# A change to a kernel

A Trainium2 kernel in raw Bass. Each change is traced through the code before it is run; then its result is given, and at the end why.

## The inputs

From the reference program:

~~~python
kernel_name = 'mk_conv_seq_d2_conv_nchw256_r2_78722a'
~~~

The reference program's inputs, by name, type and shape:

~~~text
x: float32 [16, 128, 32, 32]
L0_conv_ln1_g: float32 [128]
L0_conv_ln1_b: float32 [128]
L0_conv_qkv_w: float32 [384, 128]
L0_conv_qkv_b: float32 [384]
L0_conv_proj_w: float32 [128, 128]
L0_conv_proj_b: float32 [128]
L0_conv_rpb_table: float32 [225, 8]
L0_conv_ln2_g: float32 [128]
L0_conv_ln2_b: float32 [128]
L0_conv_w1: float32 [512, 128]
L0_conv_b1: float32 [512]
L0_conv_w2: float32 [128, 512]
L0_conv_b2: float32 [128]
L0_conv_rpi: int32 [64, 64]
L1_conv_in_w: float32 [128, 128, 1, 1]
L1_conv_in_b: float32 [128]
L1_conv_out_w: float32 [128, 128, 1, 1]
L1_conv_out_b: float32 [128]
L1_conv_dilh_w: float32 [128, 1, 1, 7]
L1_conv_dilv_w: float32 [128, 1, 7, 1]
L1_conv_pyr_w: float32 [4, 32, 4, 3, 3]
L1_conv_pyr_b: float32 [4, 32]
L1_conv_fuse_w: float32 [128, 1, 1, 1]
L1_conv_fuse_b: float32 [128]
L1_conv_dw11_w: float32 [128, 1, 1, 1]
L1_conv_dw11_b: float32 [128]
L1_conv_cr_w: float32 [3, 128, 1, 3, 3]
L1_conv_cr_b: float32 [3, 128]
L1_conv_batt_w1: float32 [16, 128, 1, 1]
L1_conv_batt_b1: float32 [16]
L1_conv_batt_w2: float32 [5, 16, 1, 1]
L1_conv_batt_b2: float32 [5]
L1_conv_conv_w: float32 [128, 128, 1, 1]
L1_conv_conv_b: float32 [128]
L1_conv_fac_w: float32 [128, 128, 1, 1]
L1_conv_fac_b: float32 [128]
L1_conv_fgm_w1: float32 [128, 128, 1, 1]
L1_conv_fgm_b1: float32 [128]
L1_conv_fgm_w2: float32 [128, 128, 1, 1]
L1_conv_fgm_b2: float32 [128]
L1_conv_fgm_alpha: float32 [128, 1, 1]
L1_conv_fgm_beta: float32 [128, 1, 1]
L1_conv_fgm_boost: float32 [128, 1, 1]
L1_conv_vis_w: float32 [1, 128, 3, 3]
L1_conv_vis_b: float32 [1]
L1_conv_base_weights: float32 [5]
~~~

## The kernel

This version passes the check below. Parts that the changes do not touch are left out, as marked.

~~~python
from contextlib import ExitStack
import numpy as np
import concourse.bass as bass
from concourse import mybir
F32 = mybir.dt.float32
I32 = mybir.dt.int32
ALU = mybir.AluOpType
ACT = mybir.ActivationFunctionType
AX = mybir.AxisListType
IMAGES, C, SIDE = 16, 128, 32
TOK = SIDE * SIDE
P = 128
CH = TOK // P
HALF = TOK // 2
WS, HEADS = 8, 8
WT = WS * WS
HD = C // HEADS
# ... lines 18 to 23 stand in the diff
DILS = (1, 6, 12, 20)
S1 = SIDE + 2
GRID1 = S1 * S1
GIVEN = {0: (22, 3), 1: (28, 2)}
AXIS_DIL, AXIS_TAPS = 11, 7
REL = (2 * WS - 1) ** 2
BATT = C // 8
ROUTES = 5
def layout(*entries):
    at, where = 0, {}
    for name, width in entries:
        where[name] = (at, width)
        at += width
    return where, at
COLS, NCOLS = layout(
    ("ln1_g", 1), ("ln1_b", 1), ("q_b", 1), ("k_b", 1), ("v_b", 1), ("ln2_g", 1), ("ln2_b", 1),
    ("b1", FC), ("b2", 1), ("in_b", 1), ("out_b", 1), ("fac_b", 1), ("conv_b", 1),
    ("fuse_w", 1), ("fuse_b", 1), ("pyr_b", 1), ("given_w", 1), ("given_pyr_b", 1), ("given_b", 1), ("vis_b", 1),
    ("batt_b1", 1), ("dilh", AXIS_TAPS), ("dilv", AXIS_TAPS), ("mixw", ROUTES * 10), ("cr_b2", 1))
ROWS, NROWS = layout(("proj_b", C), ("fgm_b1", C), ("fgm_b2", C), ("boost", C), ("batt_b2", ROUTES),
                     ("base", ROUTES))
MATS, NMATS = layout(
    ("qkv", 3 * C), ("proj", C), ("w1", FF), ("w2", FF), ("in", C), ("out", C), ("fac", C),
    ("conv", C), ("fgm1", C), ("fgm2", C), ("vis", 32), ("batt1", BATT), ("batt2", ROUTES),
# ... lines 48 to 54 stand in the diff
    cos, sin = np.cos(ang), np.sin(ang)
    pack = np.zeros((n, n))
    pack[:, 0], pack[:, 1] = 1, cos[:, 16]
    pack[:, 2::2], pack[:, 3::2] = cos[:, 1:16], -sin[:, 1:16]
    unpack = np.zeros((n, n))
    unpack[0], unpack[1] = 1, cos[16]
    unpack[2::2], unpack[3::2] = 2 * cos[1:16], -2 * sin[1:16]
    unpack /= n
    full = np.block([[cos, -sin], [sin, cos]])
    inv = np.block([[cos, sin], [-sin, cos]]) / n
    def diag(*blocks):
        size = sum(len(b) for b in blocks)
        out, at = np.zeros((size, size)), 0
# ... lines 68 to 71 left out
    inv_odd = np.concatenate([-inv[n:], inv[:n]])
    unpack_odd = np.zeros((n, n))
    unpack_odd[2::2], unpack_odd[3::2] = -unpack[3::2], unpack[2::2]
    c = np.zeros((P, NCONS))
    def put(name, value):
        at, width = CONS[name]
        c[:, at:at + width] = value
    put("ident", np.eye(P))
    put("dft_h", diag(pack, pack, pack, pack))
    put("dft_w0", diag(pack, pack, full))
    put("dft_w", diag(full, full))
    put("even0", 0.5 * diag(unpack, unpack, inv))
    put("even", 0.5 * diag(inv, inv))
    put("odd0", 0.5 * diag(unpack_odd, unpack_odd, inv_odd))
    put("odd", 0.5 * diag(inv_odd, inv_odd))
    put("idft_h", diag(unpack, unpack, unpack, unpack))
    freq = np.minimum(np.arange(n), n - np.arange(n)) / n
    packed_k = np.array([0, 16] + [k for k in range(1, 16) for _ in range(2)])
    high = np.zeros((CH, 2, 2, n))
    for g in range(CH):
        for s in range(2):
            for r in range(2):
                kh = 2 * g + s
                kw = np.arange(n)
                if kh == 0:
                    kh, kw = 16 * r, packed_k
# ... lines 98 to 104 stand in the diff
        def sb(name, *free, dt=F32):
            return ctx.enter_context(nc.sbuf_tensor(name, [P, *free], dt))
        def sem(name):
            return ctx.enter_context(nc.semaphore(name))
        cons_sb, cols_sb, mats_sb = sb("cons_sb", NCONS), sb("cols_sb", NCOLS), sb("mats_sb", NMATS)
        rows_sb = sb("rows_sb", NROWS)
        def con(name):
            at, width = CONS[name]
            return cons_sb[:, at:at + width]
        def col(name, k=0):
            return cols_sb[:, COLS[name][0] + k:COLS[name][0] + k + 1]
        def row(name):
# ... lines 117 to 121 left out
        ident = con("ident")
# ... lines 123 to 133 left out
        rel_bias = sb("rel_bias", HEADS * WT)
        boost = sb("boost", CH, C)
        base = sb("base", ROUTES)
        half_vis_b = sb("half_vis_b", 1)
        dc_b2 = sb("dc_b2", P)
        tiny = sb("tiny", 8)
        x_in = sb("x_in", TOK)
        xw = sb("xw", TOK)
        attn_out = sb("attn_out", TOK)
        nC1 = attn_out
        x1T = sb("x1T", CH, C)
        resT = sb("resT", CH, C)
        nT = sb("nT", CH, C)
        nC = sb("nC", TOK)
        qC, kC = sb("qC", TOK), sb("kC", TOK)
# ... lines 149 to 155 stand in the diff
        shift1, shift2 = sb("shift1", CH), sb("shift2", CH)
# ... lines 157 to 163 stand in the diff
        hv, py = sb("hv", SIDE, SIDE), sb("py", SIDE, SIDE)
        pyr_given = sb("pyr_given", SIDE - GIVEN[0][0] + 1, S1)
        pyr_stack = sb("pyr_stack", 4, GRID1)
        pyr_grid = pyr_stack.rearrange("p j (h w) -> p j h w", w=S1)
        xs = sb("xs", TOK)
        fft = sb("fft", 6, TOK)
        fa, fb, fc, fd, xe, xo = (fft[:, k] for k in range(6))
        PARTS = 17 * SIDE
        w1_scaled, w2_scaled = sb("w1_scaled", C), sb("w2_scaled", C)
        hidden = fft[:, 2:6]
        relu = fb
        edge = sb("edge", SIDE, SIDE)
# ... lines 176 to 191 left out
        bank = [ctx.enter_context(nc.psum_tensor(f"bank{i}", [P, HALF], F32)) for i in range(8)]
# ... lines 193 to 204 left out
        onehot_ready = sem("onehot_ready")
# ... lines 206 to 222 left out
        q_ps = sem("q_ps")
        k_ps = sem("k_ps")
        q_sb = sem("q_sb")
        k_sb = sem("k_sb")
        kh_dma = sem("kh_dma")
        v_ps = sem("v_ps")
        v_sb = sem("v_sb")
        s_ps = sem("s_ps")
        s_biased = sem("s_biased")
        s_sub = sem("s_sub")
        s_exp = sem("s_exp")
        o_scaled = sem("o_scaled")
# ... lines 235 to 240 stand in the diff
        ln2_std = sem("ln2_std")
        ln2_inv = sem("ln2_inv")
        n2T_sb = sem("n2T_sb")
        n2T_ps = sem("n2T_ps")
        n2C_sb = sem("n2C_sb")
        up_ps = sem("up_ps")
        up_sb = sem("up_sb")
        down_ps = sem("down_ps")
        xm_sb = sem("xm_sb")
        in_ps = sem("in_ps")
        act_sb = sem("act_sb")
        abs_sb = sem("abs_sb")
# ... lines 253 to 332 left out
        def _(sp):
# ... lines 334 to 336 left out
            sp.dma_start(rows_sb[:], rows.broadcast_to([P, NROWS])).then_inc(loaded, 16)
            sp.dma_start(x_in[:], x[0]).then_inc(x_loaded, 16)
            index = k_heads_flat[:, 0:WT * WT].bitcast(I32)
            low, high = slice(0, WT * WT // 2), slice(WT * WT // 2, WT * WT)
            sp.dma_start(index[:, low], rel_index[:, low].broadcast_to([P, WT * WT // 2])).then_inc(index_low, 16)
            sp.dma_start(index[:, high], rel_index[:, high].broadcast_to([P, WT * WT // 2])).then_inc(index_high, 16)
# ... lines 343 to 383 left out
            def spread_keys(i):
                sp.wait_ge(k_sb, 2 * i + 2)
                for h in range(HEADS):
                    part = slice(HD * h, HD * h + HD)
# ... lines 388 to 397 left out
            def convolutions(n, late):
                spread_edge(n)
                if late is not None:
# ... lines 401 to 417 left out
        def _(pe):
            def turn4(dst, src, k):
                for c in range(4):
                    at = (4 * k + c) * P
                    last = pe.transpose(dst[:, c * P:(c + 1) * P], src[:, at:at + P], ident)
                return last
            def multiply4(dst, src, k, weights, first=None):
                for c in range(4):
                    at = (4 * k + c) * P
                    rhs = first if first is not None and at == 0 else weights
                    last = pe.matmul(dst[:, c * P:(c + 1) * P], src[:, at:at + P], rhs, start=True, stop=True)
# ... lines 429 to 436 left out
            def key_products(i, k, b):
                pe.wait_ge(nC_sb, 2 * i + k + 1)
                pe.matmul(bank[b][:], w_qkv[:, C:2 * C], nC1[:, HALF * k:HALF * k + HALF],
                          start=True, stop=True).then_inc(k_ps, 1)
            def query_products(i, k, b):
                pe.wait_ge(nC_sb, 2 * i + k + 1)
                pe.matmul(bank[b][:], w_qkv[:, 0:C], nC1[:, HALF * k:HALF * k + HALF],
                          start=True, stop=True).then_inc(q_ps, 1)
            def v(i, k, b):
                wv = w_qkv[:, 2 * C:3 * C].rearrange("p (g e d) -> p e g d", g=HP, e=2)
                for w in range(8):
                    t = nC1[:, (8 * k + w) * WT:(8 * k + w + 1) * WT]
# ... lines 449 to 452 left out
            def scores(i, j):
                if j == 0:
                    pe.wait_ge(kh_dma, 16 * HEADS * i + 16 * HEADS)
# ... lines 456 to 458 left out
                for e in range(2):
                    w = 2 * j + e
                    last = pe.matmul(bank[2][64 * e:64 * e + 64, :], qC[:, w * WT:(w + 1) * WT],
                                     k_heads[:, :, w], start=True, stop=True)
                last.then_inc(s_ps, 1)
            def prob_transposes(i, j):
                pe.wait_ge(s_exp, 8 * i + j + 1)
                if j == 0:
                    pe.wait_ge(v_sb, 2 * i + 2)
                else:
                    pe.wait_ge(pT_sb, 8 * i + j)
                for g in range(HP):
                    last = pe.transpose(bank[0][:, g * P:(g + 1) * P],
                                        score[:, j % 3, 2 * g:2 * g + 2].rearrange("p h k -> p (h k)"), ident)
                last.then_inc(pT_ps, 1)
# ... lines 474 to 493 stand in the diff
                    pe.wait_ge(s_biased, 8 * i + 8)
                else:
                    pe.wait_ge(pT_sb, 8 * i + 8)
                multiply4(bank[2 - 2 * k], attn_out, k, w_proj).then_inc(proj_ps, 1)
            def n2_transposes(i, k):
                pe.wait_ge(n2T_sb, 2 * i + k + 1)
                if k == 1:
                    pe.wait_ge(x1_sb, 2 * i + 2)
                turn4(bank[1 - k], nT_flat, k).then_inc(n2T_ps, 1)
            def up(i, t):
                k, f = divmod(t, FC)
                b = (2, 3, 1, 0, 2, 3, 1, 2)[t]
# ... lines 506 to 512 stand in the diff
                    pe.wait_ge(n2C_sb, 2 * i + 2)
                elif t > 3:
                    pe.wait_ge(up_sb, 8 * i + (1, 2, 4, 5)[t - 4])
                pe.wait_ge(n2C_sb, 2 * i + k + 1)
                pe.matmul(bank[b][:], w_up[:, f * P:(f + 1) * P], nC[:, HALF * k:HALF * k + HALF],
                          start=True, stop=True).then_inc(up_ps, 1)
            def down(i, k):
                b = (0, 3)[k]
                pe.wait_ge(up_sb, 8 * i + 4 + 4 * k)
                for c in range(4):
                    pe.matmul(bank[b][:, c * P:(c + 1) * P], x1T[:, 4 * k + c], ident, is_transpose=True,
# ... lines 524 to 528 left out
            def mlp(i, n=None, f=None):
                def half_of(which, k):
                    if f is not None:
                        which(k)
                def turn(k):
                    if n is not None:
                        pe.wait_ge(bo_sb, 2 * n + k + 1)
                    n_transposes(f, k, 4 + k)
                def key(k):
                    if n is not None:
# ... lines 539 to 614 left out
            def pyramid(n, part):
# ... lines 616 to 618 left out
                for at, tile, d, first, t, y0, y1, x0, x1, low, final in PYR_PIECES:
# ... lines 620 to 628 left out
                    elif final:
# ... lines 630 to 636 left out
            def dft_rows(n):
                for k in range(2):
                    pe.wait_ge(x2_sb, 2 * n + k + 1)
                    pe.wait_ge(pyr_sb, 2 * n + k + 1)
                    multiply4(bank[4 + k], fa, k, con("dft_h")).then_inc(h_ps, 1)
# ... lines 642 to 645 left out
            def part_products(dst, parts, k):
                for c in range(4):
                    for q in range(4):
                        a, r = divmod(4 * (4 * k + c) + q, 2)
                        at = SIDE * (r if a == 0 else a + 1)
                        last = pe.matmul(dst[32 * q:32 * q + 32, c * P:(c + 1) * P], parts[:, at:at + SIDE],
# ... lines 652 to 659 left out
            def dft_columns(n):
                for k in range(2):
                    pe.wait_ge(t_sb, 2 * n + k + 1)
                    if k == 0:
                        pe.matmul(bank[6][:, 0:P], con("dft_w0"), fa[:, 0:P], start=True, stop=True)
                        last = pe.matmul(bank[6][:, P:4 * P], con("dft_w"), fa[:, P:4 * P], start=True, stop=True)
                    else:
                        last = pe.matmul(bank[7][:], con("dft_w"), fa[:, 4 * P:8 * P], start=True, stop=True)
# ... lines 668 to 673 left out
            def inverse_even(n):
                for k in range(2):
                    pe.wait_ge(ge_sb, n + 1)
                    pe.wait_ge(w_sb, 2 * n + 2)
                    multiply4(bank[6 + k], fc, k, con("even"), con("even0")).then_inc(ae_ps, 1)
            def inverse_odd(n):
                for k in range(2):
                    pe.wait_ge(go_sb, 2 * n + k + 1)
                    multiply4(bank[4 + k], fd, k, con("odd"), con("odd0")).then_inc(ao_ps, 1)
# ... lines 683 to 690 left out
            def last_even(n):
                for k in range(2):
                    pe.wait_ge(te_sb, 2 * n + k + 1)
                    multiply4(bank[6 + k], fc, k, con("idft_h")).then_inc(be_ps, 1)
            def last_odd(n):
                for k in range(2):
                    pe.wait_ge(to_sb, 2 * n + k + 1)
                    multiply4(bank[4 + k], fd, k, con("idft_h")).then_inc(bo_ps, 1)
# ... lines 699 to 703 left out
            def conv_early(n, j):
                if j == 1:
                    pyramid(n, 4)
                elif j == 2:
                    dft_rows(n)
                elif j == 3:
                    r_even(n)
                elif j == 5:
                    inverse_even(n)
                elif j == 6:
                    turn_even(n)
                elif j == 7:
                    last_even(n)
            def conv_late(n, j):
                if j == 0:
                    pyramid(n, 3)
                elif j == 1:
                    x2_conv(n)
                elif j == 2:
                    turn_spectrum(n)
                elif j == 3:
                    dft_columns(n)
                elif j == 4:
                    r_odd(n)
                elif j == 5:
                    inverse_odd(n)
                elif j == 6:
                    turn_odd(n)
            def next_turns(i, f, k):
# ... lines 733 to 739 stand in the diff
                scores(i, 1)
                for j in range(PAIRS):
# ... lines 742 to 752 stand in the diff
                mlp(i, None, f)
            def both(n, i, f, late):
                scores(i, 0)
                in_conv(n, i + 1)
                scores(i, 1)
                edge_products(n)
                pyramid(n, 0)
                gap_products(n)
                pyramid(n, 1)
                mid_products(n)
                pyramid(n, 2)
                for j in range(PAIRS):
                    conv_early(n, j)
# ... lines 766 to 771 stand in the diff
                        out_conv(late)
                    conv_late(n, j)
                    if j == 6 and f is not None:
                        next_turns(i, f, 0)
                    elif j == 7:
                        project(i, 0, f)
# ... lines 778 to 786 stand in the diff
                n2_transposes(i, 0)
                n2_transposes(i, 1)
                mlp(i, n, f)
            def conv_only(n):
                in_conv(n, IMAGES)
                edge_products(n)
                pyramid(n, 0)
                gap_products(n)
                pyramid(n, 1)
                mid_products(n)
                pyramid(n, 2)
# ... lines 798 to 803 left out
                last_odd(n)
# ... lines 805 to 810 left out
            for k in range(3):
                pe.matmul(bank[4][:, k:k + 1], w_qkv[:, k * C:(k + 1) * C], col("ln1_b"), start=True, stop=True)
# ... lines 813 to 819 left out
            oh = [k_heads_flat[:, WT * WT:2 * WT * WT], fft[:, 0:4].rearrange("p a t -> p (a t)")]
# ... lines 821 to 828 left out
            def bias_turns(half):
                pe.wait_ge(rel_rows_sb, half + 1)
                pe.wait_ge(xT_sb, 2)
                for u in range(2):
                    for r in range(4):
                        for w in range(2):
                            at = half * HALF + (4 * u + r) * WT
                            last = pe.matmul(rel_banks[2 * half + u][64 * w:64 * w + 64, r * P:(r + 1) * P],
                                             rel_rows[:, at:at + WT], ident, start=True, stop=True)
# ... lines 838 to 861 left out
        def _(dve):
            dve.memset(ones[:], 1.0)
            dve.memset(eps[:], LN_EPS)
            def norm_stats(source, stats, mv, done, chunks=range(CH)):
                for c in chunks:
                    dve.bn_stats(stats[:, c], source(c))
                dve.drain()
# ... lines 869 to 871 left out
            def invert(mv, std, rstd, shift, done, part):
                dve.reciprocal(rstd[:, part], std[:, part])
                dve.drain()
                dve.scalar_tensor_tensor(shift[:, part], mv[:, part, 0], -1.0, rstd[:, part], ALU.mult, ALU.mult)\
# ... lines 876 to 879 left out
            def norm1(i):
                dve.wait_ge(ln1_std, i + 1)
                invert(mv1, std1, rstd1, shift1, ln1_inv, slice(0, CH))
            def bias_max(i, j):
                dve.wait_ge(s_ps, 8 * i + j + 1)
                if j >= 3:
                    dve.wait_ge(pT_ps, 8 * i + j - 2)
                dve.tensor_tensor(score[:, j % 3].rearrange("p h k -> p (h k)"), bank[2][:], rel_bias[:],
                                  ALU.add).then_inc(s_biased, 1)
                dve.drain()
                dve.tensor_reduce(row_max[:, j % 3], score[:, j % 3], AX.X, ALU.max)
                dve.drain()
                dve.tensor_tensor(score[:, j % 3], score[:, j % 3],
                                  row_max[:, j % 3].unsqueeze(2).broadcast_to([P, HEADS, WT]), ALU.subtract)\
# ... lines 894 to 903 stand in the diff
                dve.wait_ge(res_sb, i + 1)
                dve.tensor_tensor(x1T[:, 4 * k:4 * k + 4].rearrange("p c d -> p (c d)"), bank[2 - 2 * k][:],
                                  resT[:, 4 * k:4 * k + 4].rearrange("p c d -> p (c d)"), ALU.add)\
                   .then_inc(x1_sb, 1)
                dve.drain()
                norm_stats(lambda c: x1T[:, c], stats2, mv2, ln2_var, range(4 * k, 4 * k + 4))
            def norm2(i, k):
                dve.wait_ge(ln2_std, 2 * i + k + 1)
                invert(mv2, std2, rstd2, shift2, ln2_inv, slice(4 * k, 4 * k + 4))
            def gap(n):
                dve.wait_ge(act_sb, 2 * n + 2)
                dve.tensor_scalar(vec[:, 0:1], sums[:, 0:1], sums[:, 1:2], 1.0 / TOK, ALU.add, ALU.mult)\
                   .then_inc(gap_sb, 1)
            def attention_vectors(n):
# ... lines 918 to 922 left out
                dve.drain()
                dve.tensor_scalar(vec[:, 2:3], vec[:, 1:2], -1.0, None, ALU.mult)
                dve.tensor_scalar(batt_wide[0:BATT], ones[0:BATT], vec[0:BATT, 4:5], None, ALU.mult)
                dve.drain()
                dve.tensor_tensor(vec[:, 3:4], vec[:, 1:2], vec[:, 2:3], ALU.max)
                dve.drain()
                dve.tensor_scalar(vec[:, 5:6], sums[:, 2:3], vec[:, 3:4], 1.0 / TOK, ALU.mult, ALU.mult)\
                   .then_inc(mid_sb, 1)
            def scaled_input(n):
# ... lines 932 to 934 left out
                dve.tensor_scalar(vec[:, 6:7], bank[6][:, 2:3], col("conv_b"), vec[:, 3:4], ALU.add, ALU.mult)
                dve.drain()
                dve.wait_ge(r2_ps, 2 * n)
                dve.tensor_scalar(w2_scaled[:], mat("fgm2"), vec[:, 6:7], None, ALU.mult).then_inc(xs_sb, 1)
                dve.tensor_scalar(w1_scaled[:], mat("fgm1"), vec[:, 6:7], None, ALU.mult).then_inc(xs_sb, 1)
            def mirrored(dst, op):
                d = dst[:, 0:PARTS].rearrange("p (a k) -> p a k", k=SIDE)
# ... lines 942 to 945 left out
                dve.tensor_tensor(m, two[:, :, 1:16].unsqueeze(3).broadcast_to([P, 2, 15, 2]),
                                   two[:, :, 31:16:-1].unsqueeze(3).broadcast_to([P, 2, 15, 2]), op)
# ... lines 948 to 955 left out
            def route_logits(n):
                dve.wait_ge(route_e, n + 1)
                dve.scalar_tensor_tensor(route[:, 2], route[:, 1], 1.0, base[:], ALU.add, ALU.mult)
                dve.drain()
                dve.tensor_reduce(vec[:, 7:8], route[:, 2], AX.X, ALU.max)
                dve.drain()
                dve.tensor_scalar(route[:, 0], route[:, 2], vec[:, 7:8], None, ALU.subtract)\
                   .then_inc(route_d, 1)
            def route_weights(n):
# ... lines 965 to 967 left out
                dve.drain()
                dve.reciprocal(vec[:, 9:10], vec[:, 8:9])
                dve.drain()
                at = COLS["mixw"][0]
                mixw = cols_sb[:, at:at + 10 * ROUTES].rearrange("p (r k) -> p r k", r=ROUTES)
                dve.scalar_tensor_tensor(mix[:], route[:, 1].unsqueeze(2).broadcast_to([P, ROUTES, 10]), vec[:, 9:10],
                                         mixw, ALU.mult, ALU.mult)
                dve.drain()
                dve.tensor_tensor(mix[:, 4, 1:2], mix[:, 4, 1:2], vec[:, 6:7], ALU.mult)
# ... lines 977 to 982 left out
            def taps(n, which):
                for t in which:
                    a, k = divmod(t, 9)
                    src = (hor, ver)[a][:, k // 3:k // 3 + SIDE, k % 3:k % 3 + SIDE]
                    dve.drain()
# ... lines 988 to 991 left out
                    last = dve.scalar_tensor_tensor(hv[:], src, mix[:, a, k:k + 1], hv[:], ALU.mult, ALU.add)
                    if t == 17:
                        last.then_inc(hv_sb, 1)
            def r_even_bias(n):
                for k in range(2):
                    dve.wait_ge(r1_ps, 2 * n + k + 1)
                    dve.tensor_tensor(fc[:, HALF * k:HALF * k + HALF].rearrange("p (g c) -> p g c", g=4),
                                      bank[4 + k].rearrange("p (g c) -> p g c", g=4),
                                      two_b1[:].unsqueeze(1).broadcast_to([P, 4, C]), ALU.add).then_inc(r1_sb, 1)
            def boosted(n):
                for k in range(2):
                    dve.wait_ge(w_ps, 2 * n + k + 1)
                    dve.wait_ge(t_ps, 2 * n + 2)
                    last = dve.tensor_tensor(fb[:, HALF * k:HALF * k + HALF], bank[6 + k][:],
                                             boost[:, 4 * k:4 * k + 4].rearrange("p g c -> p (g c)"), ALU.mult)
                last.then_inc(w_sb, 1)
                dve.drain()
                dve.tensor_tensor(fb[0:1, 0:C], fb[0:1, 0:C], dc_b2[0:1], ALU.add).then_inc(w_sb, 1)
            def even_product(n):
                dve.drain()
                dve.tensor_tensor(fc, fc, fb, ALU.mult).then_inc(ge_sb, 1)
            def odd_product(n):
                dve.drain()
                for k in range(2):
                    h = slice(HALF * k, HALF * k + HALF)
                    dve.wait_ge(r2_ps, 2 * n + k + 1)
                    dve.tensor_tensor(fd[:, h], bank[4 + k][:], fb[:, h], ALU.mult).then_inc(go_sb, 1)
            def mix_input(n):
                dve.wait_ge(abs_sb, n + 1)
                dve.scalar_tensor_tensor(grid(xm[:]), act_in, mix[:, 3, 0:1], grid(xm[:]), ALU.mult, ALU.add)
            def mix_magnitudes(n):
                dve.drain()
                dve.scalar_tensor_tensor(xm[:], xs[:], mix[:, 4, 1:2], xm[:], ALU.mult, ALU.add)\
                   .then_inc(xm_mixed, 1)
            def gate_pyramid(n):
                dve.wait_ge(cut_sb, n + 1)
                for k in range(2):
                    dve.wait_ge(pyc_ps, 2 * n + k + 1)
                    dve.scalar_tensor_tensor(py[:, 16 * k:16 * k + 16],
                                             bank[6 + k].rearrange("p (h w) -> p h w", w=SIDE), col("cr_b2"),
                                             edge_cut[:, 16 * k:16 * k + 16], ALU.add, ALU.mult).then_inc(py_sb, 1)
            def mix_pyramid(n):
                dve.drain()
                dve.tensor_tensor(py[:], py[:], grid(xm[:]), ALU.add).then_inc(pyramid_mixed, 1)
            def gate_axes(n):
                dve.drain()
                dve.wait_ge(edge_sb, 16 * n + 16)
                dve.scalar_tensor_tensor(hv[:], edge[:], 3.0, hv[:], ALU.add, ALU.mult).then_inc(gated_sb, 1)
# ... lines 1040 to 1043 left out
            def add_magnitude(n):
                dve.drain()
                dve.wait_ge(mag_sb, n + 1)
                dve.scalar_tensor_tensor(hv[:], grid(fa), mix[:, 4, 0:1], hv[:], ALU.mult, ALU.add)
            def mixture(n):
                dve.drain()
                dve.tensor_tensor(hv[:], hv[:], py[:], ALU.add).then_inc(mixed_sb, 1)
            def conv_slot(n, j):
                if j == 0:
                    odd_part(n)
                elif j == 1:
                    mix_input(n)
                    sum_edge(n)
                elif j == 2:
                    mix_magnitudes(n)
                elif j == 3:
                    r_even_bias(n)
                elif j == 4:
                    boosted(n)
                    even_product(n)
                elif j == 5:
# ... lines 1065 to 1081 left out
            def both(n, i, f, late):
                bias_max(i, 0)
                if late is not None:
# ... lines 1085 to 1087 left out
                if late is not None:
                    add_magnitude(late)
                attention_vectors(n)
                if late is not None:
# ... lines 1092 to 1098 left out
                for j in range(1, PAIRS):
# ... lines 1100 to 1104 left out
                    elif j == 3:
# ... lines 1106 to 1110 left out
                    elif j == 2:
                        mix_magnitudes(n)
                    taps(n, range(SLOT_TAPS[j], SLOT_TAPS[j + 1]))
                if f is not None:
# ... lines 1115 to 1122 left out
                if f is not None:
                    norm1_stats(f, 1)
                taps(n, range(SLOT_TAPS[PAIRS + 1], SLOT_TAPS[PAIRS + 2]))
                if f is not None:
# ... lines 1127 to 1152 left out
            dve.drain()
            dve.tensor_scalar(base[:], row("base"), tiny[:, 0:1], None, ALU.subtract).then_inc(setup_z, 1)
            dve.wait_ge(fold_ps, 1)
            scale = float(HD) ** -0.5
            dve.tensor_scalar(fold_b[:, 0:1], bank[4][:, 0:1], col("q_b"), scale, ALU.add, ALU.mult)
# ... lines 1158 to 1161 left out
            dve.drain()
            dve.tensor_scalar(y_out[:, 0:P], ones[:], fold_b[:, 2:3], None, ALU.mult)\
               .then_inc(v_wide_ready, 1)
            index = k_heads_flat[:, 0:WT * WT].bitcast(I32)
            oh = [k_heads_flat[:, WT * WT:2 * WT * WT], fft[:, 0:4].rearrange("p a t -> p (a t)")]
            def onehot(half):
                part = slice(half * WT * WT // 2, (half + 1) * WT * WT // 2)
                for c in range(2):
                    at = CONS["iota"][0] + c
# ... lines 1171 to 1183 left out
            dve.tensor_scalar(half_vis_b[:], col("vis_b"), 0.5, None, ALU.mult)
            at = COLS["mixw"][0]
            dve.tensor_scalar(cols_sb[:, at:at + 20], cols_sb[:, at:at + 20], 0.5, None, ALU.mult)
            dve.tensor_scalar(fuse_bias[:], col("pyr_b"), col("fuse_w"), col("fuse_b"), ALU.mult, ALU.add)
            dve.tensor_scalar(given_bias[64:P], col("given_pyr_b")[64:P], col("given_w")[64:P], col("given_b")[64:P],
                              ALU.mult, ALU.add)
            dve.tensor_scalar(two_b1[:], row("fgm_b1"), 2.0, None, ALU.mult)
            dve.tensor_scalar(dc_b2[:], row("fgm_b2"), float(TOK), None, ALU.mult)
            for g in range(CH):
                at = CONS["high"][0] + g
                dve.tensor_scalar(boost[:, g], row("boost"), cons_sb[:, at:at + 1], 1.0, ALU.mult, ALU.add)
            dve.tensor_scalar(w_qkv[:, 0:C], w_qkv[:, 0:C], col("ln1_g"), scale, ALU.mult, ALU.mult)
            dve.tensor_scalar(w_qkv[:, C:3 * C], w_qkv[:, C:3 * C], col("ln1_g"), None, ALU.mult)
            dve.tensor_scalar(w_up, w_up, col("ln2_g"), None, ALU.mult)
            dve.wait_ge(setup_exp, 1)
            dve.tensor_reduce(tiny[:, 1:2], base[:], AX.X, ALU.add)
            dve.drain()
            dve.reciprocal(tiny[:, 2:3], tiny[:, 1:2])
            dve.drain()
            dve.tensor_scalar(base[:], base[:], tiny[:, 2:3], 0.5, ALU.mult, ALU.mult)
            dve.wait_ge(shift_ps, 1)
            dve.tensor_tensor(proj_shift[:], bank[4][:, P:2 * P], row("proj_b"), ALU.add)
            to = rel_bias.rearrange("p (h a g u r) -> p a u h g r", h=HEADS, a=2, g=4, u=2)
            for half in range(2):
                for u in range(2):
                    dve.wait_ge(rel_ps, 3 + 2 * half + u)
                    of = rel_banks[2 * half + u].rearrange("p (r g h) -> p h g r", r=4, g=4)
                    dve.tensor_copy(to[:, half, u], of[:, 0:HEADS])
            dve.drain()
# ... lines 1213 to 1220 left out
        def _(act_):
            act_.wait_ge(setup_z, 1)
            act_.activation(base[:], base[:], ACT.Exp).then_inc(setup_exp, 1)
            def to_windows(i):
                act_.wait_ge(x_loaded, 16 * i + 16)
                act_.wait_ge(xT_ps, 2 * i)
                for a in range(4):
                    last = act_.activation(windows(xw[:], a), natural_windows(x_in[:], a), ACT.Copy)
                last.then_inc(xw_ready, 1)
            def x_copy(i, k, b):
                act_.wait_ge(xT_ps, 2 * i + k + 1)
                act_.activation(xT[:, 4 * k:4 * k + 4].rearrange("p c d -> p (c d)"), bank[b][:], ACT.Copy)\
                    .then_inc(xT_sb, 1)
# ... lines 1234 to 1240 left out
            def normalise(dst, source, rstd, shift, chunks, done):
                for c in chunks:
                    last = act_.activation(dst[:, c], source[:, c], ACT.Identity, bias=shift[:, c:c + 1],
# ... lines 1244 to 1252 left out
            def copy(dst, src):
                return act_.activation(dst, src, ACT.Copy)
# ... lines 1255 to 1260 left out
                act_.wait_ge(n2T_ps, 2 * i + k + 1)
                copy(half(nC, k), bank[1 - k][:]).then_inc(n2C_sb, 1)
            def queries(i, k, b):
                act_.wait_ge(q_ps, 2 * i + k + 1)
                act_.wait_ge(res_sb, i + 1)
                act_.activation(qC[:, HALF * k:HALF * k + HALF], bank[b][:], ACT.Identity, bias=fold_b[:, 0:1])\
                    .then_inc(q_sb, 1)
            def keys(i, k, b):
                act_.wait_ge(k_ps, 2 * i + k + 1)
                act_.wait_ge(kh_dma, 16 * HEADS * i)
                act_.activation(kC[:, HALF * k:HALF * k + HALF], bank[b][:], ACT.Identity, bias=fold_b[:, 1:2])\
                    .then_inc(k_sb, 1)
# ... lines 1273 to 1279 stand in the diff
            def exponent(i, j):
                act_.wait_ge(s_sub, 8 * i + j + 1)
                act_.activation(score[:, j % 3].rearrange("p h k -> p (h k)"),
                                score[:, j % 3].rearrange("p h k -> p (h k)"), ACT.Exp).then_inc(s_exp, 1)
            def prob_copy(i, j):
# ... lines 1285 to 1290 stand in the diff
                    k, m = divmod(t, FC)
                    act_.wait_ge(up_ps, 8 * i + t + 1)
                    act_.activation(hidden[:, m, HALF * k:HALF * k + HALF], bank[(2, 3, 1, 0, 2, 3, 1, 2)[t]][:],
                                    ACT.Gelu, bias=fold_b[:, 3 + m:4 + m]).then_inc(up_sb, 1)
                    if f is not None:
                        if t == 3:
                            normalise1(f)
                        elif t == 5:
                            n_copy(f, 0, 4)
                            n_copy(f, 1, 5)
                        elif t == 6:
                            keys(f, 0, 6)
                            keys(f, 1, 7)
                        elif t == 7:
# ... lines 1305 to 1307 left out
                if f is not None:
# ... lines 1309 to 1317 left out
            def magnitudes(n):
                act_.drain()
                act_.wait_ge(xm_mixed, n)
                act_.activation(grid(xs), act_in, ACT.Abs, accum_out=sums[:, 2:3]).then_inc(abs_sb, 1)
            def edge_products_copy(n):
                act_.wait_ge(z_ps, n + 1)
                act_.wait_ge(z_out, 32 * n)
                act_.activation(z_sb[0:64, :, 1:1 + SIDE], bank[7][0:64].rearrange("p (h w) -> p h w", w=SIDE),
                                ACT.Copy).then_inc(z_copied, 1)
# ... lines 1327 to 1369 left out
            def other_order(dst, k):
                return dst.rearrange("c (a b) -> c b a", b=SIDE)[:, 16 * k:16 * k + 16]
            def rows_of(ps):
                return ps.rearrange("c (b a) -> c b a", a=SIDE)
            def square(dst, ps, k):
                return act_.activation(half(dst, k), ps[:], ACT.Square)
# ... lines 1376 to 1408 left out
            def square_odd(n):
                for k in range(2):
                    act_.wait_ge(bo_ps, 2 * n + k + 1)
                    square(fb, bank[4 + k], k).then_inc(bo_sb, 1)
# ... lines 1413 to 1424 left out
            def conv_early(n, j):
                if j == 0:
                    pyr_copy(n, 0)
                elif j == 1:
                    first_tap(n)
                elif j == 2:
                    edge_tanh(n)
                    row_spectrum_copy(n)
                elif j == 5:
                    inverse_even_copy(n)
                elif j == 6:
                    turn_even_copy(n)
                elif j == 7:
                    square_even(n)
            def conv_late(n, j):
# ... lines 1440 to 1442 left out
                    x2_copy(n)
                elif j == 2:
                    spectrum_turn_copy(n)
                elif j == 5:
                    inverse_odd_copy(n)
                elif j == 6:
                    turn_odd_copy(n)
                    edge_cuts(n)
            def swin_rest(i, f):
                exponent(i, 0)
                exponent(i, 1)
# ... lines 1454 to 1463 stand in the diff
                deviation2(i, 1)
                normalise2(i, 1)
                n2_copy(i, 0)
                n2_copy(i, 1)
                mlp_gelu(i, f)
            def both(n, i, f, late):
                in_gelu(n)
                magnitudes(n)
                edge_products_copy(n)
                exponent(i, 0)
                exponent(i, 1)
                route_tanh(n)
                if late is not None:
                    rectify(late)
                route_exponent(n)
# ... lines 1479 to 1497 stand in the diff
                magnitude(n)
                if f is not None:
                    deviation1(f)
                n2_copy(i, 1)
                mlp_gelu(i, f)
            def conv_only(n):
                in_gelu(n)
                magnitudes(n)
                edge_products_copy(n)
                route_tanh(n)
                rectify(n - 1)
# ... lines 1509 to 1514 left out
                square_odd(n)
# ... lines 1516 to 1519 left out
            for k in range(2):
                x_copy(0, k, k)
# ... lines 1522 to 1532 left out
                v_copy(0, k, k)
            swin_rest(0, 1)
            both(0, 1, 2, None)
            with act_.Fori(1, IMAGES - 2) as n:
                both(n, n + 1, n + 2, n - 1)
            both(IMAGES - 2, IMAGES - 1, None, IMAGES - 3)
            conv_only(IMAGES - 1)
        @block.gpsimd
        def _(pool):
            pool.memset(z_sb[:], 0.0)
            pool.drain()
            pool.sem_inc(z_zeroed, 1)
# ... lines 1545 to 1550 stand in the diff
            pool.memset(k_heads_flat[:, WT * WT:2 * WT * WT], 0.0)
            pool.drain()
            pool.sem_inc(zeroed, 1)
            pool.wait_ge(setup_dve, 1)
            def residual_in(i):
                pool.wait_ge(xT_sb, 2 * i + 2)
                pool.sem_inc(pool_turns)
                pool.wait_ge(x1_sb, 2 * i)
                pool.sem_inc(pool_turns)
                pool.tensor_tensor(resT[:], xT[:], proj_shift[:].unsqueeze(1).broadcast_to([P, CH, C]), ALU.add)\
                    .then_inc(res_sb, 1)
            mid = AXIS_TAPS // 2
            OFFSETS = [0] + [AXIS_DIL * (t - mid) for t in range(AXIS_TAPS)
                             if t != mid and abs(AXIS_DIL * (t - mid)) < SIDE]
            def axis_conv(n, a, offsets):
                dst, name = ((hor, "dilh"), (ver, "dilv"))[a]
                body = dst[:, 1:1 + SIDE, 1:1 + SIDE]
                for off in offsets:
                    weight = col(name, off // AXIS_DIL + mid)
                    if off == 0:
# ... lines 1571 to 1574 left out
                        pool.tensor_scalar(body, act_in, weight, 1.0, ALU.mult, ALU.mult)
# ... lines 1576 to 1583 left out
                    pool.drain()
                    pool.tensor_scalar(axis_part[part], of, weight, 1.0, ALU.mult, ALU.mult)
                    pool.drain()
# ... lines 1587 to 1591 left out
            def both(n, i, f):
# ... lines 1593 to 1596 left out
                if f is not None:
# ... lines 1598 to 1608 left out
def kernel(**inputs):
    import concourse.bacc as bacc
    from concourse.bass_utils import run_bass_kernel_spmd
    a = {k: np.asarray(v) for k, v in inputs.items()}
    swin = {k[8:]: v for k, v in a.items() if k.startswith("L0_conv_")}
    conv = {k[8:]: v for k, v in a.items() if k.startswith("L1_conv_")}
    cols = np.zeros((P, NCOLS), np.float32)
    def put(name, value):
        value = value.reshape(value.shape[0], -1)
        cols[:value.shape[0], COLS[name][0]:COLS[name][0] + value.shape[1]] = value
    put("ln1_g", swin["ln1_g"])
    put("ln1_b", swin["ln1_b"])
    for k, name in enumerate(("q_b", "k_b", "v_b")):
        put(name, swin["qkv_b"][k * C:(k + 1) * C])
    put("ln2_g", swin["ln2_g"])
    put("ln2_b", swin["ln2_b"])
    put("b1", swin["b1"].reshape(FC, P).T)
    put("b2", swin["b2"])
    for name in ("in_b", "out_b", "fac_b", "conv_b", "fuse_w", "fuse_b"):
        put(name, conv[name])
    mixw = np.zeros((C, ROUTES, 10), np.float32)
    for r in range(2):
        mixw[:, r, :9] = conv["cr_w"][r].reshape(C, 9)
        mixw[:, r, 9] = conv["cr_b"][r]
    mixw[:, 2, 0], mixw[:, 2, 1] = -0.15, 0.85
    mixw[:, 3, 0], mixw[:, 3, 1] = conv["dw11_w"].reshape(C), conv["dw11_b"].reshape(C)
    mixw[:, 4, 0], mixw[:, 4, 1] = conv["fgm_alpha"].reshape(C), conv["fgm_beta"].reshape(C)
    put("mixw", mixw)
    put("cr_b2", conv["cr_b"][2])
    put("pyr_b", conv["pyr_b"].reshape(-1))
# ... lines 1639 to 1641 left out
    put("vis_b", np.repeat(conv["vis_b"], P))
    put("batt_b1", conv["batt_b1"])
    put("dilh", conv["dilh_w"])
    put("dilv", conv["dilv_w"])
    rows = np.concatenate([swin["proj_b"], conv["fgm_b1"], conv["fgm_b2"], conv["fgm_boost"].reshape(-1),
                           conv["batt_b2"], conv["base_weights"]])[None]
    pyr = np.zeros((C, len(DILS), 9, 32), np.float32)
    for o in range(32):
        pyr[4 * o:4 * o + 4, :, :, o] = conv["pyr_w"][:, o].reshape(len(DILS), 4, 9).transpose(1, 0, 2)
    vis = np.zeros((C, 32), np.float32)
    vis[:, :9] = conv["vis_w"].reshape(C, 9)
    stack = np.zeros((P, 3, 4, 32), np.float32)
# ... lines 1654 to 1657 left out
    batt2 = np.zeros((P, ROUTES), np.float32)
    batt2[:BATT] = conv["batt_w2"].reshape(ROUTES, BATT).T
    table = np.zeros((2 * P, 32), np.float32)
    table[:REL, :HEADS] = swin["rpb_table"]
    mats = np.concatenate([
        swin["qkv_w"].T, swin["proj_w"].T, swin["w1"].T,
        swin["w2"].reshape(C, FC, P).transpose(2, 1, 0).reshape(P, -1),
        conv["in_w"].reshape(C, C).T, conv["out_w"].reshape(C, C).T, conv["fac_w"].reshape(C, C).T,
        conv["conv_w"].reshape(C, C).T, conv["fgm_w1"].reshape(C, C).T, conv["fgm_w2"].reshape(C, C).T,
        vis, conv["batt_w1"].reshape(BATT, C).T, batt2, pyr.reshape(C, -1),
        table.reshape(2, P, 32).transpose(1, 0, 2).reshape(P, -1), stack.reshape(P, -1)], 1)
    arrays = {
        "x_dram": np.ascontiguousarray(a["x"].reshape(IMAGES, C, TOK)),
        "cols_dram": cols,
        "rows_dram": np.ascontiguousarray(rows),
        "mats_dram": np.ascontiguousarray(mats),
        "cons_dram": shape_constants(),
        "rel_dram": np.ascontiguousarray(swin["rpi"].T.reshape(1, WT * WT)),
# ... lines 1676 to 1679 left out
    args.append(nc.dram_tensor("out_dram", (IMAGES, C, TOK), F32, kind="ExternalOutput").ap())
# ... lines 1681 to 1683 left out
    return result.results[0]["out_dram"].reshape(IMAGES, C, SIDE, SIDE)
~~~

## The check

Each version is built for the chip and then run in the instruction-level simulator with its race detector on. The run must end, and the outputs must be finite and agree with the reference within bounds. A version can fail by a data race, a semaphore race, a deadlock, NaN or inf, wrong values, a read of memory that it has not written, or a refusal by the build. The simulator fills memory that was never written with NaN and refuses most reads of bytes that still belong to an earlier tile.

## Change 1, to the kernel above

~~~diff
--- before.py
+++ after.py
@@ -18,6 +18,7 @@
 WIN = TOK // WT
 PAIRS = WIN // 2
 HP = HEADS // 2
+VW = 2 * HD + 2
 FF = 512
 FC = FF // P
 LN_EPS = 1e-5
@@ -48,7 +49,7 @@
     ("pyr", len(DILS) * 9 * 32), ("table", 2 * 32), ("stack", 3 * 4 * 32))
 CONS, NCONS = layout(
     ("ident", P), ("dft_h", P), ("dft_w0", P), ("dft_w", P), ("even0", P),
-    ("even", P), ("odd0", P), ("odd", P), ("idft_h", P), ("high", CH), ("iota", 2), ("pair", 2 * HD))
+    ("even", P), ("odd0", P), ("odd", P), ("idft_h", P), ("high", CH), ("iota", 2))
 def shape_constants():
     n = SIDE
     ang = 2 * np.pi * np.outer(np.arange(n), np.arange(n)) / n
@@ -98,7 +99,6 @@
                 high[g, s, r] = np.sqrt(freq[kh] ** 2 + freq[kw] ** 2) > 0.3
     put("high", high.reshape(CH, P).T)
     put("iota", np.stack([np.arange(P), np.arange(P) + P], 1))
-    put("pair", np.repeat(np.eye(2), [WT, WT], 0).repeat(HD, 1))
     return c.astype(np.float32)
 def swin_conv_kernel(nc, x, cols, rows, mats, cons, rel_index, out):
     with ExitStack() as ctx:
@@ -149,7 +149,7 @@
         xT = qC.rearrange("p (c d) -> p c d", c=CH)
         k_heads = sb("k_heads", HEADS, WIN, WT)
         k_heads_flat = k_heads.rearrange("p h w k -> p (h w k)")
-        v_pair = sb("v_pair", WIN, HP, 2, HD)
+        v_pair = sb("v_pair", WIN, HP, 2, HD + 1)
         score = sb("score", 3, HEADS, WT)
         probT = sb("probT", 2, HP, P)
         stats1, mv1, std1, rstd1 = sb("stats1", CH, 6), sb("mv1", CH, 2), sb("std1", CH), sb("rstd1", CH)
@@ -157,7 +157,8 @@
         nT1 = sb("nT1", CH, C)
         stats2, mv2, std2, rstd2 = sb("stats2", CH, 6), sb("mv2", CH, 2), sb("std2", CH), sb("rstd2", CH)
         row_max = sb("row_max", 3, HEADS)
-        inverse = sb("inverse", 2, P)
+        inverse = sb("inverse", 2, HEADS)
+        attn_tok = sb("attn_tok", 2, C)
         xm = sb("xm", TOK)
         act = sb("act", SIDE, SIDE)
         hor, ver, pyr = sb("hor", S1, S1), sb("ver", S1, S1), sb("pyr", S1, S1)
@@ -235,6 +236,8 @@
         pT_ps = sem("pT_ps")
         pT_sb = sem("pT_sb")
         o_ps = sem("o_ps")
+        oT_ps = sem("oT_ps")
+        oT_sb = sem("oT_sb")
         proj_ps = sem("proj_ps")
         x1_sb = sem("x1_sb")
         ln2_var = sem("ln2_var")
@@ -474,20 +477,19 @@
             def values(i, j):
                 pe.wait_ge(pT_sb, 8 * i + j + 1)
                 if j >= 2:
-                    pe.wait_ge(o_scaled, 8 * i + j - 1)
+                    pe.wait_ge(oT_sb, 8 * i + j - 1)
                 ps = bank[(1, 3)[j % 2]]
-                for e in range(2):
-                    w = 2 * j + e
-                    for g in range(HP):
-                        pe.matmul(ps[32 * g:32 * g + 32, e * WT:(e + 1) * WT],
-                                  v_pair[:, w, g].rearrange("p e d -> p (e d)"),
-                                  probT[:, j % 2, g, e * WT:(e + 1) * WT], start=True, stop=True)
                 for g in range(HP):
-                    last = pe.matmul(ps[32 * g:32 * g + 32, P:2 * P], con("pair"),
-                                     probT[:, j % 2, g], start=True, stop=True)
+                    for e in range(2):
+                        last = pe.matmul(ps[64 * e:64 * e + 64, VW * g:VW * g + VW],
+                                         probT[:, j % 2, g, e * WT:(e + 1) * WT],
+                                         v_pair[:, 2 * j + e, g].rearrange("p e d -> p (e d)"), start=True, stop=True)
                 last.then_inc(o_ps, 1)
+            def value_turn(i, j):
+                pe.wait_ge(o_scaled, 8 * i + j + 1)
+                pe.transpose(bank[(1, 3)[j % 2]][:, 3 * P:4 * P], attn_tok[:, j % 2], ident).then_inc(oT_ps, 1)
             def project(i, k, f=None):
-                pe.wait_ge(o_scaled, 8 * i + 4 * k + 4)
+                pe.wait_ge(oT_sb, 8 * i + 4 * k + 4)
                 if k == 0 and f is not None:
                     pe.wait_ge(xT_sb, 2 * f + 1)
                 elif k == 0:
@@ -506,7 +508,7 @@
                 if t == 0:
                     pe.wait_ge(x1_sb, 2 * i + 1)
                 elif t == 1:
-                    pe.wait_ge(o_scaled, 8 * i + 8)
+                    pe.wait_ge(oT_sb, 8 * i + 8)
                 elif t == 2:
                     pe.wait_ge(n2C_sb, 2 * i + 1)
                 elif t == 3:
@@ -733,7 +735,7 @@
                 if k == 0:
                     pe.wait_ge(s_biased, 8 * i + 8)
                 else:
-                    pe.wait_ge(o_scaled, 8 * i + 7)
+                    pe.wait_ge(oT_sb, 8 * i + 7)
                 x_transposes(f, k, 2 - k)
             def swin_rest(i, f):
                 scores(i, 0)
@@ -742,11 +744,15 @@
                     if j + 2 < PAIRS:
                         scores(i, j + 2)
                     prob_transposes(i, j)
+                    if j >= 2:
+                        value_turn(i, j - 2)
                     if j == 6:
                         next_turns(i, f, 0)
                     values(i, j)
+                value_turn(i, 6)
+                project(i, 0, f)
+                value_turn(i, 7)
                 next_turns(i, f, 1)
-                project(i, 0, f)
                 project(i, 1)
                 n2_transposes(i, 0)
                 n2_transposes(i, 1)
@@ -766,6 +772,8 @@
                     if j + 2 < PAIRS:
                         scores(i, j + 2)
                     prob_transposes(i, j)
+                    if j >= 2:
+                        value_turn(i, j - 2)
                     if j == 0 and late is not None:
                         pe.wait_ge(z_copied, n + 1)
                         pe.wait_ge(xs_sb, 2 * n + 1)
@@ -778,9 +786,11 @@
                     if j == 1:
                         pe.wait_ge(given_sb, 2 * n + 2)
                     values(i, j)
+                value_turn(i, 6)
+                last_odd(n)
+                value_turn(i, 7)
                 if f is not None:
                     next_turns(i, f, 1)
-                last_odd(n)
                 project(i, 1)
                 pyramid_conv(n, 0)
                 pyramid_conv(n, 1)
@@ -894,10 +904,11 @@
                    .then_inc(s_sub, 1)
             def scale_values(i, j):
                 dve.wait_ge(o_ps, 8 * i + j + 1)
-                ps = bank[(1, 3)[j % 2]]
-                dve.reciprocal(inverse[:, j % 2], ps[:, P:2 * P])
-                dve.drain()
-                dve.tensor_tensor(attn_out[:, P * j:P * j + P], ps[:, 0:P], inverse[:, j % 2], ALU.mult)\
+                ps = bank[(1, 3)[j % 2]][:, 0:HP * VW].rearrange("p (h d) -> p h d", d=HD + 1)
+                dve.reciprocal(inverse[:, j % 2], ps[:, :, HD])
+                dve.drain()
+                dve.tensor_tensor(attn_tok[:, j % 2].rearrange("p (h d) -> p h d", d=HD), ps[:, :, 0:HD],
+                                  inverse[:, j % 2].unsqueeze(2).broadcast_to([P, HEADS, HD]), ALU.mult)\
                    .then_inc(o_scaled, 1)
             def residual_stats(i, k):
                 dve.wait_ge(proj_ps, 2 * i + k + 1)
@@ -1273,7 +1284,7 @@
             def v_copy(i, k, b):
                 act_.wait_ge(v_ps, 2 * i + k + 1)
                 for e in range(2):
-                    dst = v_pair[64 * e:64 * e + 64, 8 * k:8 * k + 8, :, e].rearrange("p w g d -> p (w g) d")
+                    dst = v_pair[64 * e:64 * e + 64, 8 * k:8 * k + 8, :, e, 0:HD].rearrange("p w g d -> p (w g) d")
                     src = bank[b][64 * e:64 * e + 64, :].rearrange("p (w d) -> p w d", d=HD)
                     last = act_.activation(dst, src, ACT.Copy)
                 last.then_inc(v_sb, 1)
@@ -1285,6 +1296,10 @@
                 act_.wait_ge(pT_ps, 8 * i + j + 1)
                 act_.activation(probT[:, j % 2].rearrange("p g t -> p (g t)"), bank[0][:], ACT.Copy)\
                     .then_inc(pT_sb, 1)
+            def value_copy(i, j):
+                act_.wait_ge(oT_ps, 8 * i + j + 1)
+                act_.activation(attn_out[:, P * j:P * j + P], bank[(1, 3)[j % 2]][:, 3 * P:4 * P], ACT.Copy)\
+                    .then_inc(oT_sb, 1)
             def mlp_gelu(i, f):
                 act_.activation(first_gelu[:], ones[:, 0:1], ACT.Gelu)
                 for t in range(2 * FC):
@@ -1454,10 +1469,15 @@
                 to_windows(f)
                 for j in range(PAIRS):
                     prob_copy(i, j)
-                    if j >= 6:
-                        x_copy(f, j - 6, 8 - j)
+                    if j >= 2:
+                        value_copy(i, j - 2)
+                    if j == 6:
+                        x_copy(f, 0, 2)
                     if j + 2 < PAIRS:
                         exponent(i, j + 2)
+                value_copy(i, 6)
+                value_copy(i, 7)
+                x_copy(f, 1, 1)
                 deviation2(i, 0)
                 normalise2(i, 0)
                 deviation1(f)
@@ -1479,19 +1499,25 @@
                 for j in range(PAIRS):
                     conv_early(n, j)
                     prob_copy(i, j)
+                    if j >= 2:
+                        value_copy(i, j - 2)
                     if j == 0 and late is not None:
                         out_copy(late)
                     conv_late(n, j)
                     if f is not None:
                         if j == 3:
                             to_windows(f)
-                        elif j >= 6:
-                            x_copy(f, j - 6, 8 - j)
+                        elif j == 6:
+                            x_copy(f, 0, 2)
                     if j + 2 < PAIRS:
                         exponent(i, j + 2)
+                value_copy(i, 6)
+                square_odd(n)
+                value_copy(i, 7)
+                if f is not None:
+                    x_copy(f, 1, 1)
                 deviation2(i, 0)
                 normalise2(i, 0)
-                square_odd(n)
                 deviation2(i, 1)
                 normalise2(i, 1)
                 n2_copy(i, 0)
@@ -1545,6 +1571,10 @@
             for padded in (hor, ver, pyr, pyr_given):
                 pool.memset(padded[:], 0.0)
             pool.memset(v_pair[:], 0.0)
+            pool.drain()
+            for e in range(2):
+                pool.memset(v_pair[64 * e:64 * e + 64, :, :, e, HD:HD + 1], 1.0)
+            pool.drain()
             pool.wait_ge(onehot_ready, 4)
             pool.memset(k_heads_flat[:, 0:WT * WT], 0.0)
             pool.wait_ge(rel_ps, 2)
~~~

### Trace

**Step 1. Hunks in order.**
- `VW = 2 * HD + 2` = 34 is new, and the `pair` constant and its `put` go.
- `v_pair` grows to (16, 4, 2, 17), `inverse` shrinks to (2, 8), and `attn_tok` (2, 128) is new.
- Semaphores `oT_ps` and `oT_sb` are new.
- `values` now puts tokens on PSUM partitions of bank 1 or 3, columns 0..135. `value_turn` transposes into columns 384..511 of the same bank.
- `project`, `up` and `next_turns` wait on `oT_sb` instead of `o_scaled`.
- PE order changes in `swin_rest` and `both`, where `last_odd` moves ahead of `next_turns(i, f, 1)`.
- `scale_values` writes `attn_tok`, `v_copy` writes `0:HD`, and `value_copy` on ScalarE writes `attn_out`.
- ScalarE order changes: `x_copy(f, 1, 1)` leaves the loop and `square_odd` moves forward.
- GpSimd writes ones into column HD of `v_pair`.

**Step 2. Constants and space.** HD = 128/8 = 16 and HP = 4. `v_pair` goes from 8192 to 8704 bytes (+512), `inverse` from 1024 to 64 (-960), `attn_tok` adds 1024, and the constants lose 128. Net growth is 448 bytes per partition. The total cannot be formed with lines left out, and the growth is small. No printed line still names `con("pair")`.

**Step 3. Does the new product compute the same thing?** `probT[:, j % 2, g, e * WT:(e + 1) * WT]` is [128, 64]: rows are (head of the pair, key), columns are the tokens of window 2j+e. It is stationary, so the output has 64 rows, `ps[64 * e:64 * e + 64, ...]`. The moving operand `v_pair[:, 2 * j + e, g]` is [128, 34]. Rows 0..63 hold V at columns 0..15 and one at 16; rows 64..127 hold V at 17..32 and one at 33; the rest is zero. Column 17h+d is thus head h = 2g+e', dimension d, and column 17h+16 is that head's sum. For g = 3 the columns are 102..135, inside `0:HP * VW` = 136. `ps[:, :, HD]` gives [128, 8], matching `inverse[:, j % 2]`. The scaled result lands at channel 16h+d, the same as the old row 32g+16e+d. The transpose gives channels by 128 tokens, copied to `attn_out[:, P * j:P * j + P]`. Values agree.

**Step 4. Operand rules.** Output starts are partitions 0 and 64, and both halves use all 128 rows of the array, so different row tiles do not arise. Each output stays in one bank. Every matmul starts its own group and nothing accumulates, so cleared written bits do no harm. The DVE multiply takes one PSUM input and one SBUF input. In `v_copy`, the window step is 136 and the pair step is 34, so `(w g)` merges with step 34.

**Step 5. Are the ones there before they are read?** GpSimd clears `v_pair`, drains, writes ones at partitions `64 * e`, and drains. The first drain matters, since cores do not wait for one another. Later come `pool.drain()` and `pool.sem_inc(zeroed, 1)`. `v_copy` writes only `0:HD`, so the ones survive every image. The waiters on `zeroed` are left out, but the zero blocks of `v_pair` are published by this same later increment, and the ones precede it.

**Step 6. Banks 1 and 3 across the loop.** Take i = 0.
- j = 0, 1: `values` fills bank 1, then bank 3; no turn yet.
- j = 2: `value_turn(0, 0)` waits `o_scaled` ≥ 1, so DVE has finished bank 1. PE writes columns 384..511. `value_copy(0, 0)` waits `oT_ps` ≥ 1. `values(0, 2)` waits `oT_sb` ≥ 1, so ScalarE has left bank 1 before PE overwrites it. DVE may be reading bank 3 meanwhile, a different bank.
- j = 5: the turn of 3 waits `o_scaled` ≥ 4, and `values(0, 5)` waits `oT_sb` ≥ 4.
- j = 7: the turn of 5 waits 6, and `values` waits `oT_sb` ≥ 6.

Tail: the turn of 6 waits 7, and the turn of 7 waits 8. No collision appears between TensorE, DVE and ScalarE.

**Step 7. Bank users after the loop.** `next_turns(i, f, 1)` writes bank 1 after `oT_sb` ≥ 8i+7, which is `value_copy(i, 6)`, bank 1's last reader. `x_copy(f, 1, 1)` then reads it. `n2_transposes(i, 0)` writes bank 1 after `n2T_sb`, raised by `normalise2(i, 0)`, which follows `x_copy(f, 1, 1)` on the strict FIFO of ScalarE. Bank 3 is next written by `up` t = 1, after `oT_sb` ≥ 8i+8. `project(i, 0, f)` waits for `xT_sb` 2f+1 before bank 2, and `project(i, 1)` waits for `pT_sb` 8i+8 before bank 0.

**Step 8. SBUF reuse.** `attn_tok[:, j % 2]` is rewritten after `o_ps` of j+2. `values(i, j+2)` had waited `oT_sb` ≥ 8i+j+1, which follows the turn of j. Across images, `values(i+1, 0)` comes after `value_turn(i, 6)` in PE order, and matmuls complete in order. `attn_out` is also `nC1`: could ScalarE overwrite it while V, keys or queries read it? The first write follows `oT_ps`, raised by a PE transpose later than those products. The next `n_copy` follows `up_ps` of t = 5, later than both projections. `inverse` has a drain between its writer and reader.

**Step 9. Does a cycle of waits arise?** In iteration j, PE issues the turn of j-2 before `values(i, j)`; it needs only DVE's scaling of j-2, whose `o_ps` came two trips earlier. The old `values` waited for that same count. ScalarE runs `prob_copy(j)`, then `value_copy(j-2)`; PE issues their producers as `prob_transposes(j)` and `value_turn(j-2)`, in the same order. In `swin_rest`, `project(i, 0, f)` needs `oT_sb` 4 and `xT_sb` 2f+1, both from ScalarE's loop. The tail of `both` pairs turn 6, `last_odd`, turn 7, x turns on PE with copy 6, `square_odd`, copy 7, `x_copy` on ScalarE. `last_odd` needs `to_sb`, from `turn_odd_copy` at j = 6.

**Step 10. One dependency is new for DVE.** `x_copy(f, 1, 1)` now follows `value_copy(i, 7)`, hence `scale_values(i, 7)`. If DVE ran `norm1_stats(f, 1)` first, it would hang. The DVE call sites of `scale_values` are left out. `norm1_stats(f, 1)` does stand well after the `j` loop, between the later tap slots. No printed line shows the bad order.

**Step 11. `square_odd` moved.** It writes `fb` after `bo_ps`. That count lies behind `odd_product`, the inverse transforms and `last_odd`, so DVE's reads of `fb` are finished. Banks 4 and 5 are independent of `next_turns(i, f, 1)`, and the next image's `turn(k)` in the `mlp` of `both` still waits on `bo_sb`.

**Step 12. Weighing.** No fault follows from the printed lines. The riskiest new access is the transpose into columns 384..511 of a bank that DVE has just read and PE refills. It is closed by `pe.wait_ge(o_scaled, 8 * i + j + 1)` before it and `pe.wait_ge(oT_sb, 8 * i + j - 1)` before the refill. The remaining doubt is the unseen DVE order of step 10, which would be a hang. The forecast is a pass.

Verdict before the run: it passes the check (chance of passing: 86 in 100).

### Result

The version passed the check. It also gave the right result on a Trainium2 chip.

## Why change 1 passed

A near version failed with a data race:

~~~text
RaceCondition: Serialization hazard (Pool instruction with Q7 core 0 writing SBUF partitions 64-79 then Pool instruction with Q7 core 4 writing SBUF partitions 64-79): the earlier instruction is Pool instruction #12 and engine Pool is only synchronized with Pool instructions through #10 when the current instruction issues; two Q7 cores both reading, or both writing, the same 16 SBUF partitions at the same time can corrupt data and hang the Pool engine (seen on trn2 hardware). Make the Pool engine wait for the earlier instruction's completion before it issues the current one.
Earlier instruction:
[cut]
~~~

From that version to this one:

~~~diff
--- before.py
+++ after.py
@@ -1575,4 +1575,5 @@
             for e in range(2):
                 pool.memset(v_pair[64 * e:64 * e + 64, :, :, e, HD:HD + 1], 1.0)
+            pool.drain()
             pool.wait_ge(onehot_ready, 4)
             pool.memset(k_heads_flat[:, 0:WT * WT], 0.0)
~~~

The place that could most easily break is the GpSimd setup. `pool.memset(v_pair[64 * e:64 * e + 64, :, :, e, HD:HD + 1], 1.0)` with e = 1 covers partitions 64-127 only. By the settled rule, Q7 cores in a Pool compute instruction are counted from the operand's start partition, so core 0 serves partitions 64-79 there. In a full-height memset such as `pool.memset(k_heads_flat[:, 0:WT * WT], 0.0)`, core 4 serves those partitions.

The near version lacked the `pool.drain()` after the ones. Its message names exactly this pair of cores: core 0 writing partitions 64-79, then core 4 writing them, with Pool synchronised only through an earlier instruction. The e = 1 memset is the only printed Pool setup write that starts at partition 64, and the next Pool write is the `k_heads_flat` memset, so these are the pair; `pool.wait_ge(onehot_ready, 4)` between them does not wait for Pool's own memset. The two write different tensors, so the hazard is cores sharing partitions, not overlapping bytes.

The deciding rule comes from the message: Pool must wait for the earlier instruction's completion. The added drain supplies that, and the drain before the loop does so after the full-height `pool.memset(v_pair[:], 0.0)`, which also overlaps the ones in bytes. The e = 0 memset starts at partition 0 and the e = 1 memset at 64, so these two share no partitions. Elsewhere, the `o_scaled` and `oT_sb` waits keep banks 1 and 3 apart.

The trace in hindsight. The forecast was right. Step 5 looked at the right lines but credited only the first drain, with "since cores do not wait for one another"; it listed the second without asking what it protects, so the closest risk was not closed. Recounted: VW = 34, 4 × 34 = 136, and growth 512 - 960 + 1024 - 128 = 448 bytes. The order of the DVE calls in step 10 rested on left-out lines; the pass shows no hang there. Step 5's waiters on `zeroed` and step 11's readers of `fb` are also partly unprinted, and the simulator found no race. The chip run gave the right result.

To carry over. When a Pool instruction on a partition range starting above 0 is put among full-height Pool instructions, check for a completion wait or drain on both sides of it, even where the neighbours write different tensors.
